# A change to a kernel

A Trainium2 kernel in raw Bass. Each change is traced through the code before it is run; then its result is given, and at the end why.

## The inputs

From the reference program:

~~~python
kernel_name = 'mk_xattn_seq_d4_seqx_r4_3f62eb'
~~~

The reference program's inputs, by name, type and shape:

~~~text
x: float32 [8, 512, 256]
ctx_768: float32 [8, 64, 192]
L0_xattn_Wq1: float32 [256, 1024]
L0_xattn_Wk1: float32 [256, 1024]
L0_xattn_Wv1: float32 [256, 1024]
L0_xattn_Wo1: float32 [1024, 256]
L0_xattn_bo1: float32 [256]
L0_xattn_Wq2: float32 [256, 1024]
L0_xattn_Wk2: float32 [192, 1024]
L0_xattn_Wv2: float32 [192, 1024]
L0_xattn_Wo2: float32 [1024, 256]
L0_xattn_bo2: float32 [256]
L0_xattn_Wp: float32 [256, 2048]
L0_xattn_bp: float32 [2048]
L0_xattn_W2: float32 [1024, 256]
L0_xattn_b2: float32 [256]
L0_xattn_g1: float32 [256]
L0_xattn_be1: float32 [256]
L0_xattn_g2: float32 [256]
L0_xattn_be2: float32 [256]
L0_xattn_g3: float32 [256]
L0_xattn_be3: float32 [256]
L1_xattn_pre_w1: float32 [192, 256]
L1_xattn_pre_w2: float32 [256, 256]
L1_xattn_norm_w: float32 [4, 256]
L1_xattn_in_proj_w: float32 [4, 1024, 256]
L1_xattn_conv_w: float32 [4, 512, 4]
L1_xattn_conv_b: float32 [4, 512]
L1_xattn_x_proj_w: float32 [4, 48, 512]
L1_xattn_dt_proj_w: float32 [4, 512, 16]
L1_xattn_dt_proj_b: float32 [4, 512]
L1_xattn_A_log: float32 [4, 512, 16]
L1_xattn_D_param: float32 [4, 512]
L1_xattn_out_proj_w: float32 [4, 256, 512]
L1_xattn_final_norm_w: float32 [256]
L2_xattn_ln1_w: float32 [256]
L2_xattn_ln1_b: float32 [256]
L2_xattn_ln2_w: float32 [192]
L2_xattn_ln2_b: float32 [192]
L2_xattn_ln3_w: float32 [256]
L2_xattn_ln3_b: float32 [256]
L2_xattn_Wq: float32 [256, 256]
L2_xattn_Wkv: float32 [192, 512]
L2_xattn_Wproj: float32 [256, 256]
L2_xattn_bproj: float32 [256]
L2_xattn_W1: float32 [256, 1024]
L2_xattn_b1: float32 [1024]
L2_xattn_W2: float32 [1024, 256]
L2_xattn_b2: float32 [256]
L3_xattn_Wq: float32 [256, 256]
L3_xattn_bq: float32 [256]
L3_xattn_Wk: float32 [256, 192]
L3_xattn_bk: float32 [256]
L3_xattn_Wv: float32 [256, 192]
L3_xattn_bv: float32 [256]
L3_xattn_Wd: float32 [256, 256]
L3_xattn_bd: float32 [256]
L3_xattn_g_q: float32 [256]
L3_xattn_be_q: float32 [256]
L3_xattn_g_kv: float32 [192]
L3_xattn_be_kv: float32 [192]
~~~

## The kernel

This version passes the check below. Parts that the changes do not touch are left out, as marked.

~~~python
from contextlib import ExitStack
import concourse.bass as bass
from concourse import mybir
F32 = mybir.dt.float32
ALU = mybir.AluOpType
ACT = mybir.ActivationFunctionType
AX = mybir.AxisListType
P = 128
B, T, D, DC = 8, 512, 256, 192
PRE, S1 = 64, 576
KD = D // P
M = 64
# ... lines 13 to 34 left out
        self.before, self.n = 0, n
# ... lines 36 to 40 left out
        self.before, self.n = i * share + start, 0
class Core:
    def __init__(self, nc, ctx, dram):
# ... lines 44 to 56 left out
        self.one = sb("one", [P, KI])
# ... lines 58 to 71 left out
        at = VEC[name][0] + j
# ... lines 73 to 86 left out
        self.v_full, self.v_free = core.sem(f"{stage}_v_full"), core.sem(f"{stage}_v_free")
# ... lines 88 to 95 left out
    for at, src in parts:
# ... lines 97 to 126 left out
def norm_scale_dve(e, core, nm, ln, s_done, rows, centred, std, out, g):
    e.wait_ge(ln.s_free, s_done)
    for k, r in enumerate(rows):
        last = e.scalar_tensor_tensor(out=out[0:r, k, :], in0=centred[0:r, k, :], scalar=core.v(g, k)[0:r, :],
                                      in1=std[0:r, :], op0=ALU.mult, op1=ALU.mult)
# ... lines 132 to 155 left out
    norm_scale_dve(e, core, nm, ln, S(), [r for r, _ in x], centred, std, out, g)
# ... lines 157 to 167 left out
def self_attention(core):
    at = 0
    normed, at = core.area(at, KD, T)
    centred, at = core.area(at, KD, T)
    squared, at = core.area(at, KD, T)
    std, at = core.area(at, T)
    q, at = core.area(at, 8, T)
    k_, at = core.area(at, 8, T)
    v_, at = core.area(at, 4, INNER)
    probs, at = core.area(at, 4, 2, T)
    probsT, at = core.area(at, 2, 4, T)
    nmax, at = core.area(at, 4, 2)
    sums, at = core.area(at, 4, 2)
    rsum, at = core.area(at, 4, 2)
    wq, wk, wv, wo = (wview(core, 0, 2048 * j, 2 if j < 3 else 8, INNER if j < 3 else D) for j in range(4))
    ln, nm = Lanes(core, "self"), Norm(core, "self")
# ... lines 184 to 200 left out
    with core.nc.Block() as block:
# ... lines 202 to 328 left out
        def _(e):
# ... lines 330 to 338 left out
            def body(b, more):
                V.round(b, V_SHARE, V_BEGIN)
                for m in range(0, 8, 2):
                    e.wait_ge(ln.v_full, V(1))
                    e.tensor_scalar(q[:, m, :], core.lane_v, DH0 ** -0.5, None, ALU.mult).then_inc(ln.v_free, 1)
# ... lines 344 to 363 left out
                for h in range(H0 + LAG):
# ... lines 365 to 391 left out
                    if more and g == VARIANCE_HEAD + 1:
                        e.wait_ge(nm.rstd, 2 * b + 3)
                        for k in range(KD):
                            last = e.scalar_tensor_tensor(out=normed[:, k, :], in0=centred[:, k, :], scalar=core.v("g1", k),
                                                          in1=core.lane_s, op0=ALU.mult, op1=ALU.mult)
# ... lines 397 to 479 left out
        def _(e):
            for b in range(B):
                for n in range(H0 * UNITS):
                    slot = n % (2 * UNITS)
                    e.wait_ge(rsum_ready, b * (H0 * UNITS) + (n + 1))
                    e.tensor_tensor(probs[:, slot], probs[:, slot], rsum[:, slot, :].unsqueeze(2).to_broadcast([P, 2, T]), ALU.mult) \
# ... lines 486 to 488 left out
def cross_attention_0(core):
    heads, width, side = H0, DH0, 1
    tiles, chunks = INNER // P, INNER // P
    at = 0
    normed, at = core.area(at, 2, KD, T)
    squared, at = core.area(at, KD, T)
    std, at = core.area(at, T)
    probs, at = core.area(at, QT, heads * M)
    probsT, at = core.area(at, chunks, T)
    rowmax, at = core.area(at, QT, heads)
    rowsum, at = core.area(at, QT, heads)
    folded, at = core.area(at, 3, 8, B * M)
# ... lines 501 to 512 left out
    ln, nm = Lanes(core, name), Norm(core, name)
# ... lines 514 to 534 left out
    S = in_turn([("var", 0)] + [(what, b + d) for b in range(B + 1) for what, d in (("var", 1), ("out1", -1)) if 0 <= b + d < B])
# ... lines 536 to 566 left out
    with core.nc.Block() as block:
# ... lines 568 to 596 left out
        def _(e):
            def scale(b):
                s_lane_read(e, ("var", b))
                own = normed[:, b % 2]
                e.tensor_tensor(own, own, std.unsqueeze(1).to_broadcast([P, KD, T]), ALU.mult).then_inc(nm.scaled, 1)
            scale(0)
            for n in range(TILES):
# ... lines 604 to 606 left out
                e.tensor_tensor(view, view, rowsum[:, t, :].unsqueeze(2).to_broadcast([P, heads, M]), ALU.mult).then_inc(p_ready, 1)
# ... lines 608 to 711 left out
        def _(e):
# ... lines 713 to 728 left out
            for i in range(FOLDED_K, MADE, 2):
                room(e, i)
                e.tensor_scalar(destination(i), source(i), width ** -0.5, None, ALU.mult).then_inc(copied[0], 1)
# ... lines 732 to 804 left out
def feed_forward(core, name, side, w1, w2, norm, b1, b2, gated, prefetch, beside=None, opening=None):
    at = 0
    normed, at = core.area(at, KD, T)
    centred, at = core.area(at, KD, T)
    squared, at = core.area(at, KD, T)
    std, at = core.area(at, T)
    hidden, at = core.area(at, 8, T)
    gate, at = core.area(at, 2, T)
    ln, nm = Lanes(core, name), Norm(core, name)
# ... lines 814 to 823 left out
    before = lambda lane, i: sum(which == lane for which, _ in groups[:i])
# ... lines 825 to 828 left out
    with core.nc.Block() as block:
# ... lines 830 to 887 left out
        def _(e):
# ... lines 889 to 894 left out
            def body(b, more):
                V.round(b, V_SHARE, 1)
                S.round(b, S_SHARE, 1)
                for i, (which, m) in enumerate(groups):
# ... lines 899 to 906 left out
                    if gated:
                        e.wait_ge(ln.s_free, S())
                        e.scalar_tensor_tensor(out=hidden[:, m, :], in0=bank(i), scalar=core.v(b1, m), in1=gate[:, m % 2, :],
                                               op0=ALU.add, op1=ALU.mult).then_inc(ln.v_free, 1)
# ... lines 911 to 961 left out
        self.core, self.hidden = core, hidden
# ... lines 963 to 966 left out
        core = self.core
# ... lines 968 to 992 left out
        _, at = core.area(0, 4 * KD * T)
        self.context, at = core.area(at, 2, B * M)
        self.ctx_squared, at = core.area(at, 2, B * M)
        self.ctx_std, at = core.area(at, B * M)
        self.k_all, at = core.area(at, KD, B * M)
        self.v_all, at = core.area(at, B // 2, D)
        self.kblk, at = core.area(at, 2, KD, 8 * M)
# ... lines 1000 to 1033 left out
def cross_attention_2(core):
# ... lines 1035 to 1037 left out
    at = 0
    normed, at = core.area(at, KD, T)
    centred, at = core.area(at, 2, KD, T)
    squared, at = core.area(at, KD, T)
    at = two.end
    std, at = core.area(at, T)
    q, at = core.area(at, tiles, T)
    mixed, at = core.area(at, tiles, T)
    probs, at = core.area(at, QT, heads * M)
    probsT, at = core.area(at, chunks, T)
    rowmax, at = core.area(at, QT, heads)
    rowsum, at = core.area(at, QT, heads)
    kblk, vblk, wq, wo = two.kblk, two.vblk, two.wq, two.wo
    name = "cross2"
    ln, nm = Lanes(core, name), Norm(core, name)
# ... lines 1053 to 1069 left out
    S = in_turn([("var", 0), ("query", 0)] + [
        (what, b + d) for b in range(B + 1) for what, d in (("var", 1), ("mix", -1), ("query", 1)) if 0 <= b + d < B and (what, b + d) != ("var", 0)] + [("out1", B - 1)])
# ... lines 1072 to 1083 left out
    with core.nc.Block() as block:
# ... lines 1085 to 1100 left out
        def _(e):
            def scale(b):
                s_lane_read(e, ("var", b))
                e.tensor_tensor(normed, centred[:, b % 2], std.unsqueeze(1).to_broadcast([P, KD, T]), ALU.mult).then_inc(nm.scaled, 1)
            scale(0)
            for n in range(TILES):
# ... lines 1107 to 1111 left out
                e.tensor_tensor(view, view, rowsum[:, t, :].unsqueeze(2).to_broadcast([P, heads, M]), ALU.mult).then_inc(p_ready, 1)
# ... lines 1113 to 1301 left out
    core.second.w_count = core.w_count[0]
# ... lines 1303 to 1305 left out
def last_attention(core):
    at = 0
    centred, at = core.area(at, 4, KD, T)
    squared, at = core.area(at, 4, KD, T)
    square_sum, at = core.area(at, 4, T)
    kqg, vo, offset, bias = (core.third.kqg, core.third.vo, core.third.offset, core.third.bias)
    rstd, at = core.area(at, 2, 8)
    probs, at = core.area(at, 2, QT, 2 * M)
    probsT, at = core.area(at, T)
    rowmax, at = core.area(at, 8)
    rowsum, at = core.area(at, 8)
# ... lines 1317 to 1326 left out
    with core.nc.Block() as block:
# ... lines 1328 to 1391 left out
        def _(e):
# ... lines 1393 to 1398 left out
            def shift(p):
# ... lines 1400 to 1406 left out
                e.tensor_tensor(groups(own), groups(banks[:, p % 2, :]), spread(rstd[:, p % 2, :]), ALU.mult).then_inc(soft, 1)
# ... lines 1408 to 1414 left out
            def normalise(p):
# ... lines 1416 to 1421 left out
                e.tensor_tensor(own, own, rowsum.unsqueeze(2).to_broadcast([P, 8, M]), ALU.mult).then_inc(soft, 1)
# ... lines 1423 to 1496 left out
    at = FOLD_AT + layer % 2 * (TAPS * KD * DI + DI) + j * KD * DI
    return core.work[:, at:at + KD * DI].rearrange("p (k n) -> p k n", k=KD)
def fold_row(core, layer):
    at = FOLD_AT + layer % 2 * (TAPS * KD * DI + DI) + TAPS * KD * DI
# ... lines 1501 to 1508 left out
def fold_taps(e, core):
    for layer in range(LAYERS):
        raw, taps = fold_part(core, layer, TAPS - 1), [fold_part(core, layer, j) for j in range(TAPS - 1)]
        e.wait_ge(core.taps_raw[layer % 2], RAW_LOAD * (layer // 2 + 1))
        for tap in taps:
            e.tensor_tensor(tap[:, 1, :], raw[:, 1, :], tap[:, 0, :], ALU.mult).then_inc(core.taps_folded, 1)
        e.wait_ge(core.taps_folded, layer * 7 + 3)
        for tap in taps:
            e.tensor_tensor(tap[:, 0, :], raw[:, 0, :], tap[:, 0, :], ALU.mult).then_inc(core.taps_folded, 1)
        e.wait_ge(core.taps_folded, layer * 7 + 6)
        e.tensor_tensor(raw, raw, fold_row(core, layer).unsqueeze(1).to_broadcast([P, KD, DI]), ALU.mult).then_inc(core.taps_folded, 1)
def store_taps(e, core, layer):
    at = FOLD_AT + layer % 2 * (TAPS * KD * DI + DI)
# ... lines 1522 to 1537 left out
    core.first_loaded, core.middle_loaded = core.sem("first_loaded"), core.sem("middle_loaded")
    core.out_loaded, core.z_loaded = core.sem("out_loaded"), core.sem("z_loaded")
    core.taps_raw = [core.sem("taps_raw0"), core.sem("taps_raw1")]
    core.taps_folded, core.taps_stored = core.sem("taps_folded"), core.sem("taps_stored")
    core.taps = core.nc.dram_tensor("mamba_taps", (LAYERS, P, TAPS * KD * DI), F32, kind="Internal").ap()
# ... lines 1543 to 1559 left out
LANE_V = table("E3", "C", "H1", "H2", "F0", "E1")
# ... lines 1561 to 1564 left out
def v_at(N, name):
    return BEFORE_V[name] + 1 if N[1] == -2 else val(N, len(LANE_V), V_BASE + LANE_V[name] + 1)
# ... lines 1567 to 1572 left out
def mamba(core):
    at = 0
    ring, at = core.area(at, RING, 2, TC)
    dt_rep, at = core.area(at, 2, 2, TC)
    u_rep, at = core.area(at, 2, 2, TC)
    x, at = core.area(at, 2, KI, TC)
    z, at = core.area(at, 2, KI, TC)
    dt, at = core.area(at, KI, TC)
    u, at = core.area(at, KI, TC)
    normed, at = core.area(at, 2, KD, TC + TAPS - 1)
    xdbl, at = core.area(at, TC)
    state, at = core.area(at, UN)
    decay, at = core.area(at, UN)
    decay_next, at = core.area(at, UN)
    fold, at = core.area(at, 64)
    far, at = core.area(at, 2)
    tiny, at = core.area(at, 1)
    scrap, at = core.area(at, 24)
# ... lines 1591 to 1604 left out
    ln = Lanes(core, "mamba")
    S = lambda name: core.sem(f"mamba_{name}")
# ... lines 1607 to 1612 left out
    u_done, kept, saved = S("u_done"), S("kept"), S("saved")
# ... lines 1614 to 1637 left out
    def reset_of(c):
        return 64 * (c % CHUNKS) if c % CHUNKS < B else None
    E_AT = ((23, 25), (27, 28), (30, 31), (2, 3))
    G_AT, PE_B, PE_C, PE_H, PE_F = (10, 11), (6, 5), 7, (15, 19), (24, 21, 13, 29)
    def project_x(e, m, half, c, lane, nb, full):
        p = reset_of(c)
        for j in ((3, 2), (1, 0))[half]:
            d = TAPS - 1 - j
            for a, b in ([(0, TC)] if p is None or d == 0 else [(0, p), (p + d, TC)] if p else [(d, TC)]):
# ... lines 1647 to 1668 left out
        mm.then_inc(ln.v_full, 1)
    def late_pe(e, N, j, c, xi, nb, gone):
        if j == E_AT[3][0]:
            e.wait_ge(ln.v_free, v_before(N, "E3"))
        for half in range(2):
            if j == E_AT[3][half]:
                project_x(e, 3, half, c + 1, lane_v, nb, ln.v_full)
        if j == PE_B[1]:
            if N[1] >= 0:
                e.wait_ge(gated, gated_at(previous(N), KI - 1))
            if N[1] >= 0:
                e.matmul(ybank[1], core.ident[:], chunk(c + CHUNKS - 1)[:, 1, :], start=True, stop=False)
                for k in range(KI):
                    mm = e.matmul(ybank[1], out_w[:, k, P:D], gone[:, k, :], start=False, stop=(k == KI - 1))
            else:
                mm = e.matmul(ybank[1][:, 0:2], core.ident[:], core.ident[:, 0:2], start=True, stop=True)
            mm.then_inc(y_full, 1)
        if j == PE_B[0]:
            e.wait_ge(ln.s_free, s_before(N, "B0"))
            if N[1] >= 0:
                e.matmul(lane_s, core.ident[:], chunk(c + CHUNKS - 1)[:, 0, :], start=True, stop=False)
                for k in range(KI):
                    mm = e.matmul(lane_s, out_w[:, k, 0:P], gone[:, k, :], start=False, stop=(k == KI - 1))
            else:
                mm = e.matmul(lane_s[:, 0:2], core.ident[:], core.ident[:, 0:2], start=True, stop=True)
            mm.then_inc(ln.s_full, 1)
        if j == G_AT[0]:
            e.wait_ge(ln.s_free, s_before(N, "G"))
            e.wait_ge(silu, val(N, 2, 4))
        if j in G_AT:
            for k in (0, 1) if j == G_AT[0] else (2, 3):
                mm = e.matmul(lane_s[0:48, :], x_w[:, k, :], xi[:, k, :], start=(k == 0), stop=(k == KI - 1))
            if j == G_AT[1]:
                mm.then_inc(ln.s_full, 1)
        for pair in range(2):
            if j == PE_H[pair]:
                project_dt(e, N, pair)
        if j == PE_F[2]:
            if N[1] >= 0:
                e.wait_ge(gated, gated_at(N, 0))
            project_z(e, N, 2, ybank[0], nb).then_inc(y_full, 1)
        if j == PE_F[1]:
            if N[1] >= 0:
                e.wait_ge(gated, gated_at(N, 1))
            else:
                e.wait_ge(y_added, 1)
            project_z(e, N, 1, ybank[1], nb).then_inc(y_full, 1)
        if j == PE_F[0]:
            e.wait_ge(ln.v_free, v_before(N, "F0"))
            project_z(e, N, 0, lane_v, nb).then_inc(ln.v_full, 1)
        if j == PE_F[3]:
            if N[1] >= 0:
                e.wait_ge(gated, gated_at(N, 2))
            else:
                e.wait_ge(y_free, 1)
            project_z(e, N, 3, ybank[0], nb).then_inc(y_full, 1)
    def early_pe(e, N, j, c, nb):
        if j == PE_C:
            mean_pe(e, N, nb)
        if j == E_AT[0][0]:
            e.wait_ge(ln.s_free, s_before(N, "E0"))
            e.wait_ge(ln.v_free, v_at(N, "C"))
        if j == E_AT[1][0]:
            e.wait_ge(ln.v_free, v_before(N, "E1"))
        if j == E_AT[2][0]:
            e.wait_ge(ln.s_free, s_before(N, "E2"))
        for half in range(2):
            if j == E_AT[0][half]:
                project_x(e, 0, half, c + 2, lane_s, nb, ln.s_full)
            if j == E_AT[1][half]:
                project_x(e, 1, half, c + 2, lane_v, nb, ln.v_full)
            if j == E_AT[2][half]:
                project_x(e, 2, half, c + 2, lane_s, nb, ln.s_full)
    def y_start(e, N, k, xi):
        if k == 0:
            e.wait_ge(y_free, y_free_at(N, "F3"))
        if k == 1:
            e.wait_ge(y_added, early_at(N, -1))
        if k == 2:
            e.wait_ge(y_free, y_free_at(N, "F2"))
# ... lines 1749 to 1755 stand in the diff
            for s in range(2):
                e.wait_ge(rep_in[s], rep_at(N, 2 * pair))
        ts, tv = ((0, 1), (3, 2))[pair]
        e.wait_ge(ln.s_full, s_at(N, f"H{ts}"))
        e.activation(dt[:, ts, :], lane_s, ACT.Softplus, bias=lv("dt_b", ts)).then_inc(ln.s_free, 1)
        e.wait_ge(ln.v_full, v_at(N, f"H{tv}"))
        e.activation(dt[:, tv, :], lane_v, ACT.Softplus, bias=lv("dt_b", tv)).then_inc(ln.v_free, 1)
    def slots_free(e, N, n, j):
        M, j = (N, j - 2) if j >= 2 else (previous(N), PAIRS_N + j - 2)
        m = n if M[1] == N[1] else n - 1
        if N[1] >= 0 and by_pool(j):
            e.wait_ge(scanned, scanned_at(M, 2 * j + 1))
            e.activation(state[:, 2 * j:2 * j + 2], ring_pair(m, j)[:, :, TC - 1], ACT.Copy).then_inc(kept, 1)
        elif N[1] >= 0:
            s = slot_of(2 * j)
            e.wait_ge(prod_d, prod_d_at(M, j))
            e.activation(state[:, 2 * j:2 * j + 2], banks[:, s:s + 2, TC - 1], ACT.Copy).then_inc(saved, 1)
            e.wait_ge(saved, saved_at(M, j))
    RESIDUAL = (19, 18)
    def residual(e, N, m, c):
        xc = chunk(c + CHUNKS - 1)[:, m, :] if N[1] >= 0 else scrap[:, 18 + 2 * m:20 + 2 * m]
        if m == 0:
            e.wait_ge(ln.s_full, s_at(N, "B0"))
            e.activation(xc, lane_s if N[1] >= 0 else lane_s[:, 0:2], ACT.Copy).then_inc(ln.s_free, 1)
        else:
            e.wait_ge(y_full, y_at(N, "B1"))
            e.activation(xc, ybank[1] if N[1] >= 0 else ybank[1][:, 0:2], ACT.Copy).then_inc(y_added, 1)
    def late_act(e, N, n, i, c, xi, zi, zn):
        if i == F_OUT[3] and N[1] >= 0:
            e.wait_ge(y_full, y_at(previous(N), "F3"))
            e.activation(zn[:, 3, :], ybank[0], ACT.Copy).then_inc(y_free, 1)
        if i == E_OUT[1]:
            e.wait_ge(ln.v_full, v_at(previous(N), "E1"))
            e.activation(xi[:, 1, :], lane_v, ACT.Identity, bias=lv("conv_b", 1)).then_inc(ln.v_free, 1)
        if i == E_OUT[2]:
            e.wait_ge(ln.s_full, s_at(previous(N), "E2"))
            e.activation(xi[:, 2, :], lane_s, ACT.Identity, bias=lv("conv_b", 2)).then_inc(ln.s_free, 1)
        if i == E_OUT[3]:
            e.wait_ge(ln.v_full, v_at(N, "E3"))
            e.activation(xi[:, 3, :], lane_v, ACT.Identity, bias=lv("conv_b", 3)).then_inc(ln.v_free, 1)
        if i == SILU_AT[1]:
            if N[1] >= 0:
                e.wait_ge(y_free, y_free_at(N, "F3"))
                e.wait_ge(ln.v_free, v_at(previous(N), "F0"))
            else:
                e.wait_ge(cleared, 1)
            e.activation(zn, zn, ACT.Silu).then_inc(silu, 1)
            e.preload_act_table_set("natural_log_exp_and_others")
        if i == SILU_AT[0]:
            e.wait_ge(ln.v_free, v_at(N, "E3"))
            e.wait_ge(ln.s_free, s_at(previous(N), "E2"))
            e.activation(xi, xi, ACT.Silu).then_inc(silu, 1)
            e.preload_act_table_set("natural_log_exp_and_others")
        for m in range(KD):
            if i == RESIDUAL[m]:
                residual(e, N, m, c)
        if i == G_OUT:
            e.wait_ge(ln.s_full, s_at(N, "G"))
            if N[1] >= 0:
                e.wait_ge(bc_stored, val(N, 16, 16))
            e.activation(xdbl[0:48, :], lane_s[0:48, :], ACT.Copy).then_inc(ln.s_free, 1)
        for pair in range(2):
            if i == H_OUT[pair]:
                e.preload_act_table_set("softplus")
                soft_plus(e, N, pair)
                e.preload_act_table_set("natural_log_exp_and_others")
        if i == F_OUT[2]:
            e.wait_ge(y_full, y_at(N, "F2"))
            e.activation(zi[:, 2, :], ybank[0], ACT.Copy).then_inc(y_free, 1)
        if i == F_OUT[1]:
            e.wait_ge(y_full, y_at(N, "F1"))
            e.activation(zi[:, 1, :], ybank[1], ACT.Copy).then_inc(y_free, 1)
# ... lines 1828 to 1834 stand in the diff
                e.activation(nb[:, :, 0:TAPS - 1], nb_before[:, :, TC:], ACT.Copy)
            e.activation(nb[:, :, TAPS - 1:], chunk(c + 2), ACT.Square).then_inc(squared_ready, 1)
        if i == RSTD_AT[0]:
            e.wait_ge(ln.v_full, v_at(N, "C"))
            e.activation(lane_v, lane_v, ACT.Ln, bias=core.eps[:]).then_inc(rstd, 1)
        if i == RSTD_AT[1]:
            e.wait_ge(rstd, val(N, 2, 5))
            e.activation(lane_v, lane_v, ACT.Exp, scale=-0.5).then_inc(rstd, 1)
        if i == E_OUT[0]:
            e.wait_ge(ln.s_full, s_at(N, "E0"))
            e.activation(xe[:, 0, :], lane_s, ACT.Identity, bias=lv("conv_b", 0)).then_inc(ln.s_free, 1)
    def early_dve(e, N, i, c, nb):
        if i == SCALE_AT:
            e.wait_ge(rstd, val(N, 2, 6))
        if i in (SCALE_AT, SCALE_AT + 1):
            k = i - SCALE_AT
            last = e.scalar_tensor_tensor(out=nb[:, k, TAPS - 1:], in0=chunk(c + 2)[:, k, :], scalar=lv("norm", k), in1=lane_v,
                                          op0=ALU.mult, op1=ALU.mult)
            if k == 1:
                last.then_inc(ln.v_free, 1)
    def gate(e, N, k, zi):
        e.wait_ge(summed, summed_at(N, SP_ * (k + 1) - 1))
        if k == 0:
            e.wait_ge(silu, val(N, 2, 3))
        e.tensor_tensor(zi[:, k, :], ybank[k % 2], zi[:, k, :], ALU.mult).then_inc(gated, 1)
    def times_c(e, N, n, j, h):
        i = 2 * j + h
        last = e.tensor_tensor(ring_pair(n, j)[:, h, :], banks[:, slot_of(i), :], bc[:, j % SP_, 1, :], ALU.mult)
        if h == 1:
            last.then_inc(prod_d, 1)
    def next_decay_act(e):
        e.activation(decay_next, layer_vec(core, "A_log", "A_log"), ACT.Exp).then_inc(decay_exp, 1)
    def bound_decay(e):
        e.tensor_tensor(decay_next, decay_next, tiny.to_broadcast([P, UN]), ALU.add).then_inc(decay_ready, 1)
    def times_x(e, N, pair, xi, c):
# ... lines 1870 to 1879 stand in the diff
    def spread_dt(e, k):
        s = k % 2
        for h in range(2):
            for q in range(2):
                e.dma_start(dt_rep[64 * q:64 * q + 64, s, h, :], dt[64 * h:64 * h + 64, k, :]).then_inc(rep_in[s], 16)
    def spread_u(e, k):
        s = k % 2
        for h in range(2):
            for q in range(2):
                e.dma_start(u_rep[64 * q:64 * q + 64, s, h, :], u[64 * h:64 * h + 64, k, :]).then_inc(rep_in[s], 16)
    def store_bc(e, N, b):
        e.wait_ge(ln.s_free, s_at(N, "G"))
        e.dma_start(scratch[b].rearrange("c s t -> (c s) t"), xdbl[DTR:DTR + 2 * DS, :]).then_inc(bc_stored, 16)
    def load_bc(e, N, a, q, b):
        e.dma_start(bc[64 * q:64 * q + 64, a, :, :], scratch[b][:, 2 * a + q, :].partition_broadcast(64)).then_inc(bc_ready[a // 2], 16)
    with core.nc.Block() as block:
        @block.sync
        def _(e):
            store_bc(e, (0, -1), 0)
            e.wait_ge(bc_stored, 16)
            for a in range(2):
                for q in range(2):
                    load_bc(e, (0, -1), a, q, 0)
            e.wait_ge(u_done, u_done_at((0, -1), 0, 2))
            spread_dt(e, 0)
            spread_u(e, 0)
            for a in range(2, SP_):
                for q in range(2):
                    load_bc(e, (0, -1), a, q, 0)
            e.wait_ge(u_done, KI)
            for l in range(LAYERS // 2):
                for j in range(BODIES):
                    N, c = (l, j), j % CHUNKS
                    layer = l * 2 + j // CHUNKS
                    after = (l * 2 + 2) % LAYERS if j >= CHUNKS else l * 2 + 1
                    e.wait_ge(summed, summed_at(previous(N), PAIRS_N - 1))
                    spread_dt(e, 1)
                    spread_u(e, 1)
                    if c == CHUNKS - 1:
                        load_z(e, core, after)
                    e.wait_ge(scanned, scanned_at(N, 15))
# ... lines 1921 to 1926 stand in the diff
                    spread_dt(e, 3)
                    e.wait_ge(bc_stored, val(N, 16, 32))
                    spread_u(e, 3)
                    if c == 0:
                        load_out(e, core, layer)
                    e.wait_ge(u_done, u_done_at(N, 0, 2))
                    spread_u(e, 0)
                    e.wait_ge(scanned, scanned_at(N, 47))
                    spread_dt(e, 0)
                    if c == CHUNKS - 2:
                        load_middle(e, core, after)
                    for a in range(SP_):
                        pair = 3 * SP_ + a
                        if by_pool(pair):
                            e.wait_ge(prod_q, prod_q_at(N, pair))
                        else:
                            e.wait_ge(prod_d, prod_d_at(N, pair))
                        load_bc(e, N, a, 0, (j + 1) % 2)
                        load_bc(e, N, a, 1, (j + 1) % 2)
            for a in range(SP_ // 2):
                e.wait_ge(bc_ready[a], 64 * (STEPS + 1))
            e.wait_ge(rep_in[0], 128 * (2 * STEPS + 1))
            e.wait_ge(rep_in[1], 128 * 2 * STEPS)
            e.wait_ge(core.first_loaded, FIRST_LOAD * (LAYERS + 1))
            e.wait_ge(core.z_loaded, Z_LOAD * (LAYERS + 1))
            e.wait_ge(core.middle_loaded, MIDDLE_LOAD * (LAYERS + 1))
            e.wait_ge(core.out_loaded, OUT_LOAD * (LAYERS + 1))
        @block.tensor
        def _(e):
            e.wait_ge(set_up, SET_UP)
            e.wait_ge(core.first_loaded, FIRST_LOAD)
            for j in range(PAIRS_N):
                early_pe(e, (0, -2), j, -2, normed[:, 0])
            e.wait_ge(core.z_loaded, Z_LOAD)
            e.wait_ge(core.middle_loaded, MIDDLE_LOAD)
            e.wait_ge(core.out_loaded, OUT_LOAD)
            for j in range(PAIRS_N):
                late_pe(e, (0, -1), j, -1, x[:, 0], normed[:, 0], z[:, 0])
                early_pe(e, (0, -1), j, -1, normed[:, 1])
            e.wait_ge(silu, 1)
            e.matmul(ybank[1], core.ident[:], z[:, 1, 0, :], start=True, stop=True).then_inc(summed, 1)
            for l in range(LAYERS // 2):
                for n in range(BODIES):
                    N, c = (l, n), n % CHUNKS
                    layer = l * 2 + n // CHUNKS
                    for j in range(PAIRS_N):
                        k, a = j // SP_, j % SP_
                        if a == 0:
                            if c == 0 and j == 0:
                                e.wait_ge(diag_ready, layer + 1)
                            y_start(e, N, k, x[:, n % 2])
                        if c == CHUNKS - 2 and j == E_AT[0][0]:
                            e.wait_ge(core.first_loaded, layer * FIRST_LOAD + 2 * FIRST_LOAD)
                        if c == CHUNKS - 1 and j == G_AT[0]:
                            e.wait_ge(core.middle_loaded, layer * MIDDLE_LOAD + 2 * MIDDLE_LOAD)
                        if c == CHUNKS - 1 and j == min(PE_F):
                            e.wait_ge(core.z_loaded, layer * Z_LOAD + 2 * Z_LOAD)
                        if c == 1 and j == min(PE_B):
                            e.wait_ge(core.out_loaded, layer * OUT_LOAD + 2 * OUT_LOAD)
                        late_pe(e, N, j, c, x[:, (n + 1) % 2], normed[:, (n + 1) % 2], z[:, (n + 1) % 2])
                        early_pe(e, N, j, c, normed[:, n % 2])
                        if by_pool(j):
                            e.wait_ge(prod_q, prod_q_at(N, j))
                        else:
                            e.wait_ge(prod_d, prod_d_at(N, j))
                        for h in range(2):
                            mm = e.matmul(ybank[k % 2][64 * h:64 * h + 64, :], fold, ring_pair(n, j)[:, h, :], start=False, stop=(a == SP_ - 1))
                        mm.then_inc(summed, 1)
            N = (LAYERS // 2, 0)
            e.wait_ge(gated, gated_at(previous(N), KI - 1))
            for m in range(KD):
                for k in range(KI):
                    mm = e.matmul(lanes[1 - m], out_w[:, k, m * P:(m + 1) * P], z[:, (BODIES - 1) % 2, k, :], start=(k == 0), stop=(k == KI - 1))
                mm.then_inc((ln.s_full, ln.v_full)[m], 1)
        @block.vector
        def _(e):
            e.memset(state, 0.0).then_inc(set_up, 1)
            e.memset(scrap[:, 18:22], 0.0)
            e.memset(far, FAR).then_inc(set_up, 1)
            e.memset(tiny, TINY).then_inc(set_up, 1)
            e.tensor_tensor(fold, core.ident[:, 0:64], core.ident[:, 64:128], ALU.add).then_inc(set_up, 1)
            e.memset(scrap[:, 1:2], 0.0).then_inc(prod_d, 1)
            e.memset(scrap[:, 2:3], 0.0).then_inc(prod_d, 1)
            e.memset(scrap[:, 3:4], 0.0).then_inc(gated, 1)
            for i in range(RING - 1):
                e.memset(scrap[:, 4 + i:5 + i], 0.0).then_inc(summed, 1)
            e.wait_ge(core.first_loaded, FIRST_LOAD)
            for i in range(UN):
                early_dve(e, (0, -2), i, -2, normed[:, 0])
            for i in range(UN):
                early_dve(e, (0, -1), i, -1, normed[:, 1])
            for l in range(LAYERS // 2):
                for n in range(BODIES):
                    N, c = (l, n), n % CHUNKS
                    layer = l * 2 + n // CHUNKS
                    for i in range(UN):
                        j, h = i // 2, i % 2
                        k, a = j // SP_, j % SP_
                        if c == CHUNKS - 2 and i == SCALE_AT:
# ... lines 2026 to 2032 stand in the diff
                        if h == 0:
                            e.wait_ge(fed, fed_at(N, j))
                        e.wait_ge(da_full, da_full_at(N, i))
                        da, ub = banks[:, slot_of(i), :], ring_pair(n, j)[:, h, :]
                        e.tensor_tensor_scan(ub if by_pool(j) else da, da, ub, state[:, i:i + 1], ALU.mult, ALU.add).then_inc(scanned, 1)
                        if h == 0 and j > 0 and not by_pool(j - 1):
                            e.wait_ge(scanned, scanned_at(N, i - 1))
                            times_c(e, N, n, j - 1, 1)
                        if h == 1 and not by_pool(j):
                            e.wait_ge(scanned, scanned_at(N, i - 1))
                            times_c(e, N, n, j, 0)
                        if h == 1 and j == PAIRS_N - 1 and not by_pool(j):
                            e.wait_ge(scanned, scanned_at(N, i))
                            times_c(e, N, n, j, 1)
            N = (LAYERS // 2, 0)
            gate(e, previous(N), KI - 1, z[:, (BODIES - 1) % 2])
            for m in range(KD):
                e.wait_ge((ln.s_full, ln.v_full)[m], (s_at(previous(N), "E2"), v_at(previous(N), "E1"))[m] + 1)
                xc = chunk(CHUNKS - 1)[:, m, :]
                e.tensor_tensor(xc, xc, lanes[1 - m], ALU.add)
        @block.scalar
        def _(e):
            e.preload_act_table_set("natural_log_exp_and_others")
            e.wait_ge(set_up, SET_UP)
            e.wait_ge(core.middle_loaded, MIDDLE_LOAD)
            next_decay_act(e)
            for i in range(UN):
                early_act(e, (0, -2), i, -2, x[:, 0], normed[:, 0], normed[:, 1])
            for i in range(UN):
                late_act(e, (0, -1), -1, i, -1, x[:, 0], z[:, 0], z[:, 1])
                early_act(e, (0, -1), i, -1, x[:, 1], normed[:, 1], normed[:, 0])
            for l in range(LAYERS // 2):
                for n in range(BODIES):
                    N, c = (l, n), n % CHUNKS
                    layer = l * 2 + n // CHUNKS
                    if c == 0:
                        e.wait_ge(da_full, da_full_at(previous(N), UN - 1))
                        e.wait_ge(decay_ready, layer + 1)
                        e.activation(decay, decay_next, ACT.Copy, scale=-1.0).then_inc(decay_set, 1)
                        e.wait_ge(decay_set, layer + 1)
                    for i in range(UN):
                        j, h = i // 2, i % 2
                        k, a = j // SP_, j % SP_
                        if i % 16 == 0:
                            e.wait_ge(rep_in[k % 2], rep_at(N, k))
                        if h == 0:
                            slots_free(e, N, n, j)
                        f = (2 * k + h) * SP_ + a
                        e.activation(banks[:, slot_of(i), :], dt_rep[:, k % 2, h, :], ACT.Exp, scale=decay[:, f:f + 1]).then_inc(da_full, 1)
                        if c == CHUNKS - 1 and i == H_OUT[0]:
                            e.wait_ge(core.middle_loaded, layer * MIDDLE_LOAD + 2 * MIDDLE_LOAD)
                        if c == CHUNKS - 2 and i == E_OUT[0]:
                            e.wait_ge(core.first_loaded, layer * FIRST_LOAD + 2 * FIRST_LOAD)
                        late_act(e, N, n, i, c, x[:, (n + 1) % 2], z[:, (n + 1) % 2], z[:, n % 2])
                        early_act(e, N, i, c, x[:, n % 2], normed[:, n % 2], normed[:, (n + 1) % 2])
                        if c == CHUNKS - 1 and i == 41:
                            next_decay_act(e)
        @block.gpsimd
        def _(e):
            e.memset(z, 0.0).then_inc(cleared, 1)
            e.wait_ge(set_up, SET_UP)
            e.memset(scrap[:, 11:12], 0.0).then_inc(fed, 1)
            e.wait_ge(core.middle_loaded, MIDDLE_LOAD)
            build_diag(e)
            e.wait_ge(decay_exp, 1)
            bound_decay(e)
            for pair in range(2):
                times_x(e, (0, -1), pair, x[:, 0], 0)
            for l in range(LAYERS // 2):
                for n in range(BODIES):
                    N, c = (l, n), n % CHUNKS
                    layer = l * 2 + n // CHUNKS
                    for j in range(PAIRS_N):
                        k, a = j // SP_, j % SP_
                        if k == 0:
                            e.wait_ge(bc_ready[a // 2], val(N, 64, 64))
                        if a == 0:
                            e.wait_ge(rep_in[k % 2], rep_at(N, k))
                        e.wait_ge(summed, val(N, PAIRS_N, j + 1))
                        e.tensor_tensor(ring_pair(n, j), u_rep[:, k % 2], bc[:, a, 0, :].unsqueeze(1).to_broadcast([P, 2, TC]), ALU.mult) \
                            .then_inc(fed, 1)
                        q = j - BEHIND
                        if q >= 0 and by_pool(q):
                            e.wait_ge(kept, prod_q_at(N, q))
                            e.tensor_tensor(ring_pair(n, q), ring_pair(n, q), bc[:, q % SP_, 1, :].unsqueeze(1).to_broadcast([P, 2, TC]), ALU.mult) \
# ... lines 2118 to 2127 left out
def final_norm(core):
    two, last = Second(core), Third(core)
    core.second, core.third = two, last
# ... lines 2131 to 2136 left out
    with core.nc.Block() as block:
# ... lines 2138 to 2272 left out
        def _(e):
            def scale(b):
                e.wait_ge(rooted, b + 1)
                for k in range(KD):
                    x = core.X[:, k, b, PRE:S1]
                    done = e.scalar_tensor_tensor(out=x, in0=x, scalar=core.v("final", k), in1=lane(b), op0=ALU.mult, op1=ALU.mult)
# ... lines 2279 to 2283 left out
            ones = core.one[:, 0:1].to_broadcast([P, P])
            for k in range(KD):
                e.tensor_scalar(last.beq_rep[:, k, :], ones, core.v("beq", k), None, ALU.mult)
                e.tensor_scalar(last.bq_rep[:, k, :], ones, core.v("bq", k), None, ALU.mult)
# ... lines 2288 to 2291 left out
            for to, gain, ready in ((last.context, "gkv", last.dve), (two.context, "l2w", two.ctx_dve)):
                for k, r in CTX_ROWS:
                    done = e.scalar_tensor_tensor(out=to[0:r, k, :], in0=two.context[0:r, k, :], scalar=core.v(gain, k)[0:r, :],
                                                  in1=two.ctx_std[0:r, :], op0=ALU.mult, op1=ALU.mult)
# ... lines 2296 to 2310 left out
            for m in range(KD):
                e.wait_ge(last.act, MADE_ACT["q0"] + m)
                e.tensor_scalar(last.kqg[:, m, :], last.kq[:, m, :], core.v("gq", m), None, ALU.mult).then_inc(last.dve, 1)
# ... lines 2314 to 2321 left out
def start(core):
    d = core.dram
    c_ready = core.const_ready
    with core.nc.Block() as block:
# ... lines 2326 to 2331 left out
        def _(e):
# ... lines 2333 to 2336 left out
            e.memset(core.one[:], 1.0).then_inc(c_ready, 1)
# ... lines 2338 to 2342 left out
def build(nc, dram, out):
    with ExitStack() as ctx:
        core = Core(nc, ctx, dram)
        core.out = out
        start(core)
        for stage in STAGES:
            first = len(core.taken)
            stage(core)
            if stage is mamba:
# ... lines 2352 to 2401 left out
~~~

## The check

Each version is built for the chip and then run in the instruction-level simulator with its race detector on. The run must end, and the outputs must be finite and agree with the reference within bounds. A version can fail by a data race, a semaphore race, a deadlock, NaN or inf, wrong values, a read of memory that it has not written, or a refusal by the build. The simulator fills memory that was never written with NaN and refuses most reads of bytes that still belong to an earlier tile. The race detector takes semaphore waits and drains, with what follows from them, as order. Queue order serves between TensorE's matmuls and transposes, except in the row-tile case below; on another engine it does not order a compute instruction's write after an earlier compute instruction's read, whatever the distance. It also counts as data races, when nothing orders them, two engines on one PSUM bank and 32-partition quadrant, reads included; two matmuls from different row tiles of one tiling mode into one bank and quadrant; and two Pool instructions in which different Q7 cores both read or both write the same 16 partitions, the cores being counted from each operand's start partition. A wait on an engine's compute instruction covers its earlier compute instructions. Most reads of SBUF or PSUM bytes last written under another tensor's name are refused, padding included.

## Change 1, to the kernel above

~~~diff
--- before.py
+++ after.py
@@ -1749,7 +1749,9 @@
         if k == 3:
             e.wait_ge(y_free, y_free_at(N, "F1"))
         e.matmul(ybank[k % 2], diag[:, k, :], xi[:, k, :], start=True, stop=False)
-    E_OUT, G_OUT, F_OUT, SILU_AT = (59, 3, 9, 13), 29, (55, 49, 33, 1), (15, 7)
+    E_OUT, G_OUT, F_OUT = (59, 3, 9, 15), 29, (55, 49, 33, 1)
+    SILU_AT = (21, 5)
+    GATE_AT = (21, 37, 55)
     H_OUT = (37, 45)
     def soft_plus(e, N, pair):
         if N[1] >= 0:
@@ -1828,7 +1830,7 @@
         if i == F_OUT[0]:
             e.wait_ge(ln.v_full, v_at(N, "F0"))
             e.activation(zi[:, 0, :], lane_v, ACT.Copy).then_inc(ln.v_free, 1)
-    SQUARE_AT, RSTD_AT, SCALE_AT = 5, (21, 23), 26
+    SQUARE_AT, RSTD_AT, SCALE_AT = 5, (23, 24), 26
     def early_act(e, N, i, c, xe, nb, nb_before):
         if i == SQUARE_AT:
             if N[1] != -2:
@@ -1870,10 +1872,12 @@
         e.wait_ge(ln.s_free, s_at(N, ("H0", "H3")[pair]))
         e.wait_ge(ln.v_free, v_at(N, ("H1", "H2")[pair]))
         at = slice(2 * pair, 2 * pair + 2)
-        e.tensor_tensor(u[:, at, :], dt[:, at, :], xi[:, at, :], ALU.mult).then_inc(u_done, 1)
+        p = reset_of(c)
+        e.tensor_tensor(u[:, at, :], dt[:, at, :], xi[:, at, :], ALU.mult).then_inc(u_done, 2 if p is None else 1)
+        if p is None:
+            return
         e.wait_ge(u_done, u_done_at(N, pair, 1))
-        p = reset_of(c)
-        e.tensor_tensor(scrap[:, 12:14] if p is None else dt[:, at, p], far, core.one[:, 0:2], ALU.mult).then_inc(u_done, 1)
+        e.tensor_tensor(dt[:, at, p], far, core.one[:, 0:2], ALU.mult).then_inc(u_done, 1)
     def build_diag(e):
         e.tensor_tensor(diag, core.ident[:].unsqueeze(1).to_broadcast([P, KI, P]),
                         layer_vec(core, "D", "D").unsqueeze(2).to_broadcast([P, KI, P]), ALU.mult).then_inc(diag_ready, 1)
@@ -1921,6 +1925,7 @@
                     spread_dt(e, 2)
                     spread_u(e, 2)
                     if c == CHUNKS - 2:
+                        e.wait_ge(ln.v_free, v_at(N, "E3"))
                         load_first(e, core, after)
                     store_bc(e, N, (j + 1) % 2)
                     e.wait_ge(scanned, scanned_at(N, 31))
@@ -2026,7 +2031,7 @@
                             e.wait_ge(core.first_loaded, layer * FIRST_LOAD + 2 * FIRST_LOAD)
                         early_dve(e, N, i, c, normed[:, n % 2])
                         for f in range(KI - 1):
-                            if i == 16 * (f + 1) + 7:
+                            if i == GATE_AT[f]:
                                 gate(e, N, f, z[:, n % 2])
                         if i == 7:
                             gate(e, previous(N), KI - 1, z[:, (n + 1) % 2])
~~~

### Trace

1. Hunks in order.
 - Constants: `E_OUT[3]` 13→15, `SILU_AT` (15,7)→(21,5), new `GATE_AT` (21,37,55). These touch x, z, ybank, `silu`, `ln.v_free`.
 - `RSTD_AT` (21,23)→(23,24): lane_v, `rstd`.
 - `times_x`: with no reset point, one Pool instruction increments `u_done` by 2; the write to `scrap[:, 12:14]` and a Pool wait go away.
 - Sync: a wait on `ln.v_free` before `load_first`.
 - DVE gates: 23, 39, 55 become 21, 37, 55.

2. `silu` order. ACT runs zn at i=5 and xi at i=21; before it was 7 and 15. zn still comes first. In the prologue (0,-1) zn gives 1 and xi gives 2; in (0,0) they give 3 and 4. PE's `e.wait_ge(silu, 1)` before reading `z[:, 1, 0, :]`, the gate's `val(N, 2, 3)` and G's `val(N, 2, 4)` keep their meaning. Both increments come from ACT.

3. Is zn complete at i=5? zn[3] is written at i=1; the wait on `y_free_at(N, "F3")` is for that very instruction and covers earlier ACT writes, F2 at 33, F1 at 49, F0 at 55 of the last body. In the prologue, `e.wait_ge(cleared, 1)` stands before the Silu, and no ACT write to z occurs before i=5. The gate at DVE i=7 uses the other half of z. Closed.

4. Is xi complete at i=21? Pieces come at 59 (last body), 3, 9 and 15; `v_free` at E3 is the one at 15 and covers the rest. Readers: G at PE j=10 waits on `silu`; `times_x` waits on H0's `s_free`, which ACT gives at i=37, after 21; `y_start` is a body later. No reader slips ahead.

5. Table sets. i=5 has Silu, then a preload, then Square; i=21 has Silu and a preload, then Ln at 23 and Exp at 24. Each Silu is followed by the preload of the ln/exp set, as at the old places. Exp waits for `rstd` `val(N, 2, 5)` from Ln, so the in-place lane_v rewrite is ordered.

6. Lane v chain. PE E3 at j=2,3; ACT frees it at 15; `mean_pe` fills C at j=7 (its body is left out); Ln at 23; Exp at 24; DVE scale at 26 and 27, freeing C; H1 at j=15. Can the chain close a cycle? ACT 15 needs the slots of pair 5: scan 11, or the product that DVE finishes at i=12. DVE 26 needs ACT 24, which needs the slots of pair 10: scan 21, or the product at DVE i=22. All lie before 26.

7. PE j=10 now needs ACT 21. ACT 20 takes the slots of pair 8: scan 17, or the product finished at DVE i=18. ACT 18 and 19 need B1 and B0 from PE j=5 and 6. PE j=8 needs `y_added` from ACT 18, which follows from PE 5. DVE up to 18 needs fed 9, and thus PE only RING pairs behind. None of these needs PE 10.

8. Gate 0 at DVE 21 needs PE pair 7. If Pool makes that product, it waits for `kept` from ACT 18, whose input is scan 15; if DVE does, `times_c` ended at i=16. Pool must first feed pair 7+BEHIND, which needs PE at 7+BEHIND-RING. RING and BEHIND are left out, but this Pool order does not depend on DVE 21. PE 7 itself needs E3 freed (ACT 15), which needs no DVE instruction past 12. No cycle. ybank[0] is next written at PE j=13, behind `gated_at(N, 0)`; PE j=8 starts ybank[1], a different bank.

9. Gate 1 at DVE 37 needs PE pair 15. PE 13 needs gate 0 (21). PE 15 needs ACT 29 for xdbl and DVE 27 for C. A Pool product for 15 needs `kept` at ACT 34 (scan 31); ACT 33 reads F2 from PE 13. A DVE product for 15 ends at i=32. Could a hidden `times_x` stand before that Pool product? It would wait for ACT 37, which needs slots of pair 16 (scan 33, or DVE 34) and H0/H1, which PE issues at j=15 before its product wait. It still does not reach DVE 37. PE j=21 waits for gate 1, now earlier. Gate 2 stays at 55.

10. `u_done`. A pair gave 1+1; now 2, or 1+1 where p exists. The total per body stays 4. The prologue calls with c=0, where `reset_of(0)` is 0, so its `p` is not None and both instructions remain; `wait_ge(u_done, KI)` reaches 4. Sync waits for the second value, which in the one-instruction case comes with u written.

11. What did the dropped Pool wait guard? It ordered the dt read before the far write; where p exists it stays. Where p is None there is no dt write, and the removed scrap write has no printed reader. For u 2:4 sync relies on scan 15 of the next body: scan 15 follows fed of pair 7, a later Pool instruction, whose wait covers the multiplication. ACT's dt rewrite in `soft_plus` follows `rep_in` waits, and ACT already consumed later fed work through `scanned` before 37. Ordered.

12. `load_first` in body CHUNKS-2. Sync follows scan 15, thus `da_full` of i=15. That exponential is issued before `late_act(15)`, so with E3 at 15 scan 15 alone no longer proves that E3's PE reads and the `conv_b` read ended. At the old 13 it did. The new `e.wait_ge(ln.v_free, v_at(N, "E3"))` closes this: ACT increments after PE's `v_full` and its own `conv_b` read. Other loads: `load_middle` sits after scan 47, later than H at 45; `load_z` after the last body's pairs; neither uses an altered index.

13. Can the new wait hang or race? E3 needs E1 freed at ACT 3 and PE j=3, nothing from sync after `spread_u(e, 2)`. Later v increments follow E3's through the lane chain (C is freed only after PE refills the lane), so no other increment can meet the value first. For a layer change, `first_loaded` is waited on before PE j=23, DVE 26 and ACT 59.

14. Prologue. ACT (0,-2) runs Ln at 23 and Exp at 24 on C from PE j=7. In (0,-1), PE 10 waits for ACT 21, which needs E3 (PE 3), B1 and B0 (PE 5, 6); ACT has no slot waits there. It runs through.

15. Weighing. No operand type or memory is new and no buffer grows. The riskiest access is the `load_first` DMA against E3's weight and `conv_b` reads, closed by the added `v_free` wait. Remaining doubt is in left-out count functions and the Pool position of `times_x`. The forecast is a pass.

Verdict before the run: it passes the check (chance of passing: 87 in 100).

### Result

The version passed the check. It also gave the right result on a Trainium2 chip.

## Why change 1 passed

A near version failed with a data race:

~~~text
RaceCondition: Single-core race (core 0)
WRITE(weights1) without proper synchronization with prior op READ(weights1) which is PE instruction #6375, but this WRITE is only synchronized with PE instructions through #6372. The current op is SDMA packets on HWDGE queue of SP (qSPDynamicHW) engines 0,1,2,3,4,5,6,7,8,9,10,11,12,13,14,15 (#471 on engine 0).
Prior Instruction I-16888 :  PE Matmult out=[dt.float32@banks_set+3072:[[4096, 128], [1, 512]]] in=[dt.float32@work_set+22530:[[25728, 128], [1, 512]], dt.float32@weights1_set+2432:[[8192, 128], [1, 128]]] start_tensor_calc=False stop_tensor_calc=False tile_size=(128, 128) tile_position=(0, 0) 
[cut]
~~~

From that version to this one:

~~~diff
--- before.py
+++ after.py
@@ -1926,4 +1926,5 @@
                     spread_u(e, 2)
                     if c == CHUNKS - 2:
+                        e.wait_ge(ln.v_free, v_at(N, "E3"))
                         load_first(e, core, after)
                     store_bc(e, N, (j + 1) % 2)
~~~

The easiest place to break is `load_first` in the body where `c == CHUNKS - 2`. Its DMA overwrites weights that E3's matmuls (PE pairs 2 and 3) read.

Before the change `E_OUT[3]` was 13. ACT drained E3 before issuing the exponential for i=15, so sync's earlier wait on `scanned_at(N, 15)` covered the matmuls. At 15, ACT issues that exponential first and only then runs `late_act`, so scan 15 can finish without E3 having been read out. The added `e.wait_ge(ln.v_free, v_at(N, "E3"))` restores the order: ACT gives that increment only after PE's `v_full`.

The near version lacks exactly this line. Its message reports a WRITE of `weights1` by an SP DMA against PE #6375, with PE synchronized only through #6372. The message does not name the stage, but the one line that differs waits for E3's lane to be freed and clears the report, so the 512-column matmul that reads `weights1` is one that E3's `v_full` covers.

The deciding rule is in the message: a write needs synchronization with the prior read on another engine. That the exponential precedes the drain comes from the code.

The other moves hold too. The two Silus keep their order. Gate 0 at DVE 21 needs scan 15 or a product finished at DVE 16, and gate 1 at 37 needs scan 31 or DVE 32. `u_done` still rises by 2 per pair.

The trace in hindsight. The forecast was right. Step 12 decided it: it saw that `da_full` of i=15 is issued before `late_act(15)`, that the old 13 was covered, and that the added `v_free` wait closes the gap. The near run confirms the PE half of that finding; its message shows no `conv_b` conflict, so that half is not run. Steps 8 and 9 rested on left-out values of `RING` and `BEHIND` and on the unseen Pool position of `times_x`; step 6 on the left-out body of `mean_pe`. The pass settles the doubt about deadlock and about the left-out count functions for this version.

To carry over. When a consumer that frees a PSUM lane moves later in an engine's order, recheck every DMA that overwrites that lane's matmul weights behind an indirect wait: the increment it waits on may now be issued before the consumer, even within the same loop index.
